# A change to a kernel

A Trainium2 kernel in raw Bass. Each change is traced through the code before it is run; then its result is given, and at the end why.

## The inputs

From the reference program:

~~~python
kernel_name = 'mk_lm_tower_d1_tok_ids4096_r4_dd9431'
~~~

The reference program's inputs, by name, type and shape:

~~~text
x: int32 [2, 2048]
L0_tok_W: float32 [1024, 4100]
L0_tok_b: float32 [1024]
L0_attn_w_qkv: float32 [1536, 1024]
L0_attn_b_qkv: float32 [1536]
L0_attn_w_o: float32 [1024, 1024]
L0_attn_b_o: float32 [1024]
L0_ffn_W_base: float32 [1024, 1024]
L0_ffn_b_base: float32 [1024]
L0_ffn_enc0: float32 [32, 1024]
L0_ffn_enc1: float32 [8, 1024]
L0_ffn_coefs0: float32 [3, 1024, 32]
L0_ffn_coefs1: float32 [3, 1024, 8]
L0_ffn_mask0: bool [3, 1024, 32]
L0_ffn_mask1: bool [3, 1024, 8]
~~~

## The kernel

This version passes the check below. Parts that the changes do not touch are left out, as marked.

~~~python
from contextlib import ExitStack
import numpy as np
import concourse.bass as bass
from concourse import mybir
P = 128
F32 = mybir.dt.float32
F32R = mybir.dt.float32r
BF16 = mybir.dt.bfloat16
I32 = mybir.dt.int32
U8 = mybir.dt.uint8
ALU = mybir.AluOpType
ACT = mybir.ActivationFunctionType
AX = mybir.AxisListType.X
BATCH, SEQ, D, VOCAB, ORDER = 2, 2048, 1024, 1024, 4
HEADS, KV_HEADS, HD = 32, 8, 32
GROUP = HEADS // KV_HEADS
Q_DIM, KV_DIM = HEADS * HD, KV_HEADS * HD
QKV_DIM = Q_DIM + 2 * KV_DIM
EPS = 1e-5
R0, R1, E = 32, 8, 3
R = R0 + R1
SBUF_BYTES = 212832
SCALING = 16.0 / 32.0
DC = D // P
TOKENS = BATCH * SEQ
CT = 512
CHUNKS = TOKENS // CT
TPC = CT // P
QK_TILES = (Q_DIM + KV_DIM) // P
Q_TILES = Q_DIM // P
TILES = TOKENS // P
W_SLOTS = 4
FOUR_EARLY = 2
WR_AT = (SBUF_BYTES - 4 * DC * R - 4 * 7 * P - 4 * 24 * D) // 4
NORM_BEHIND = 3
QT = SEQ // P
QC = SEQ // CT
ALL_HEADS = BATCH * HEADS
GROUPS = ALL_HEADS // GROUP
MASKED = -1e30
K_ROWS, M_ROW = 96, 96
class Steps:
    def __init__(self, eng, sem, base):
        self.eng, self.sem, self.at = eng, sem, base
    def do(self, ins):
        self.at = self.at + 1
        ins.then_inc(self.sem, 1)
        self.eng.wait_ge(self.sem, self.at)
def pass_waits(eng, passed):
    eng.sem_inc(passed, 1)
def stats_at(n):
    return (2, 4, 6, 8) if n == 0 else (0, 2, 4, 6)
def turns_at(n):
    return (6, 8) if n == 0 else (5, 7)
def load_queries(sp, hand, q_hi, q_lo, g, c):
    for r, q in enumerate((q_hi, q_hi, q_lo)):
        rows = q[g * P:(g + 1) * P, c * CT:(c + 1) * CT]
        sp.dma_start(hand.qs[c][r * HD:(r + 1) * HD].bitcast(F32), rows.rearrange("(h d) t -> d h t", d=HD)
                     ).then_inc(hand.q_loaded[c], 16)
def load_keys(sp, dst, strips, g, c, loaded):
    for r, k in enumerate(strips):
        sp.dma_start(dst[r * HD:(r + 1) * HD, c * CT:(c + 1) * CT].bitcast(F32),
                     k[g * HD:(g + 1) * HD, c * CT:(c + 1) * CT]).then_inc(loaded[c], 16)
class Handover:
    def __init__(self, nc, ctx):
        sb = lambda n, s, d: ctx.enter_context(nc.sbuf_tensor(n, s, d))
        sem = lambda n: ctx.enter_context(nc.semaphore(n))
# ... lines 68 to 74 stand in the diff
            self.stats, self.mv = held("stats_c", [P, 2, 6], F32), held("mv_c", [P, 2], F32)
            self.var, self.std, self.rstd = (held(n, [P, 1], F32) for n in ("var_c", "std_c", "rstd_c"))
        sb("small_room", [P, 6 * P], F32)
        with ExitStack() as of_a:
            held = lambda n, s, d: of_a.enter_context(nc.sbuf_tensor(n, s, d))
            self.hbuf = held("hbuf", [P, 2, TPC, D], F32)
        with ExitStack() as of_b:
            held = lambda n, s, d: of_b.enter_context(nc.sbuf_tensor(n, s, d))
            self.qs = [held(f"qs{c}", [P, GROUP, CT], F32R) for c in range(2)]
            self.k_max, self.k_score = held("k_max", [P, SEQ], F32R), held("k_score", [P, SEQ], F32R)
        with ExitStack() as of_prep:
            held = lambda n, s, d: of_prep.enter_context(nc.sbuf_tensor(n, s, d))
            held("below_prep", [P, 6 * D], F32)
            self.cf, self.mkf = held("cf", [P, DC, E, R], F32), held("mkf", [P, DC, E, R], F32)
        with ExitStack() as of_c:
            held = lambda n, s, d: of_c.enter_context(nc.sbuf_tensor(n, s, d))
            self.o_in = held("o_in", [P, 2, 2, DC, P], F32)
            self.w_in = [held(f"w_in{k}", [P, D], F32) for k in range(2)]
            self.h_in = held("h_in", [P, 2, D], F32)
        sb("first_room", [P, 8 * D], F32)
        with ExitStack() as early:
            held = lambda n, s, d: early.enter_context(nc.sbuf_tensor(n, s, d))
            self.four = [held(f"four{c}", [P, D], F32) for c in range(DC)]
            self.base = held("base", [P, DC, D], F32)
            held("below_wr", [P, WR_AT], F32)
            self.wr = held("wr", [P, DC, R], F32)
        self.rot_stored = [sem(f"rot_stored{s}") for s in range(2)]
        self.v_stored = [sem(f"v_stored{t}") for t in range(TPC)]
        self.q_loaded = [sem(f"q_loaded{c}") for c in range(QC)]
        self.k_max_loaded = [sem(f"k_max_loaded{c}") for c in range(QC)]
        self.masks_in, self.masks_done = sem("masks_in"), sem("masks_done")
        self.coefs_in, self.prep = sem("coefs_in"), sem("prep")
        self.four_in = [sem(f"four_in{c}") for c in range(DC)]
        self.stored = [sem(f"stored{s}") for s in range(2)]
        self.recip_stored = sem("recip_stored")
        self.o_loaded = [sem(f"o_loaded{s}") for s in range(2)]
        self.w1_loaded = [sem(f"w1_loaded{s}") for s in range(3)]
def part_a(nc, hand, x_ctx, tables, tok_b, w_qkv_t, b_qk, b_v, rope, h_dram, q_hi, q_lo, k_hi, k_lo, v_dram, ident_in,
           mask_qk, mask_kq, coefs, mask, fourier_t):
    with ExitStack() as ctx:
        sb = lambda n, s, d: ctx.enter_context(nc.sbuf_tensor(n, s, d))
        sem = lambda n: ctx.enter_context(nc.semaphore(n))
        hbuf, ident = hand.hbuf, hand.ident
        sb("four_room", [P, FOUR_EARLY * D], F32)
        w_hi = sb("w_hi", [P, DC, QKV_DIM], F32R)
        w_lo = sb("w_lo", [P, DC, QKV_DIM], F32R)
        x_hi = sb("x_hi", [P, DC, CT], F32R)
        x_lo = sb("x_lo", [P, DC, CT], F32R)
        tab = sb("tab", [P, 2, CT], F32)
        rotation = sb("rotation", [P, 6, CT], F32)
        qf, qsw, qrot = (rotation[:, 2 * k:2 * k + 2, :] for k in range(3))
        rot_hi = sb("rot_hi", [P, 2, CT], F32R)
        rot_lo = sb("rot_lo", [P, 2, CT], F32R)
# ... lines 128 to 142 left out
        qk_ps = ctx.enter_context(nc.psum_tensor("qk_ps", [P, 2, CT], F32))
        v_ps = ctx.enter_context(nc.psum_tensor("v_ps", [P, 2, 512], F32))
        consts = sem("consts")
        w_loaded = [sem(f"w_loaded{s}") for s in range(W_SLOTS)]
        w_hi_done, w_lo_done = sem("w_hi_done"), sem("w_lo_done")
        idx_loaded = sem("idx_loaded")
        gathered = [sem(f"gathered{t}") for t in range(TPC)]
        h_ready, h_stored = sem("h_ready"), [sem(f"h_stored{t}") for t in range(TPC)]
        ln_step, var_ready, std_ready = sem("ln_step"), sem("var_ready"), sem("std_ready")
        norm_ready, xn_ready, tr_ready = sem("norm_ready"), sem("xn_ready"), sem("tr_ready")
        x_hi_done, x_lo_done = sem("x_hi_done"), sem("x_lo_done")
        qk_ready, qf_done = sem("qk_ready"), sem("qf_done")
        rot_step, rot_done = sem("rot_step"), sem("rot_done")
        rhi_done, rlo_done = sem("rhi_done"), sem("rlo_done")
        rot_stored, v_stored = hand.rot_stored, hand.v_stored
        tab_loaded = sem("tab_loaded")
        dve_passed, pool_passed = sem("dve_passed"), sem("pool_passed")
        v_ready, v_done = sem("v_ready"), sem("v_done")
        mk8 = tokb[:, 0:DC * E * R // 4].bitcast(U8).rearrange("p (c e r) -> p c e r", e=E, r=R)
        block = ctx.enter_context(nc.Block())
        LAST = CHUNKS - 1
        @block.sync
        def _(sp):
            sp.dma_start(idx[:], x_ctx).then_inc(idx_loaded, 16)
            sp.dma_start(ident[:], ident_in).then_inc(consts, 16)
            sp.dma_start(tokb[:], tok_b.rearrange("(a d) -> a d", a=1).broadcast_to([P, D])).then_inc(consts, 16)
            sp.dma_start(bqk[:], b_qk).then_inc(consts, 16)
            sp.dma_start(bv[:], b_v.rearrange("(a d) -> a d", a=1).broadcast_to([P, KV_DIM])).then_inc(consts, 16)
            for c in range(DC):
                if c >= W_SLOTS:
                    sp.wait_ge(w_lo_done, c - W_SLOTS + 1)
                sp.dma_start(w_in[c % W_SLOTS], w_qkv_t[c * P:(c + 1) * P, :]).then_inc(w_loaded[c % W_SLOTS], 16)
            sp.dma_start(tab[:], rope[0]).then_inc(tab_loaded, 16)
            def store_h(m, t):
                sp.wait_ge(h_ready, m * TPC + t + 1)
                sp.dma_start(h_dram[m * CT + t * P:m * CT + (t + 1) * P, :], hbuf[:, m % 2, t, :]
                             ).then_inc(h_stored[t], 16)
            def store_rotated(n, f):
                sp.wait_ge(rlo_done, n * QK_TILES + f + 1)
                b, cols = n // QC, slice((n % QC) * CT, (n % QC + 1) * CT)
                hi, lo, row = (q_hi, q_lo, b * Q_DIM + f * P) if f < Q_TILES else \
                    (k_hi, k_lo, b * KV_DIM + (f - Q_TILES) * P)
                for dst, src in ((hi, rot_hi), (lo, rot_lo)):
                    sp.dma_start(dst[row:row + P, cols], src[:, f % 2, :].bitcast(F32)).then_inc(rot_stored[f % 2], 16)
            def store_v(n, t):
                sp.wait_ge(v_done, n * TPC + t + 1)
                sp.dma_start(v_dram[n // QC, :, (n % QC) * TPC + t, :], vt[:, t, :]).then_inc(v_stored[t], 16)
            def attention_operands():
                sp.wait_ge(tr_ready, TILES)
                for s in range(2):
# ... lines 193 to 199 stand in the diff
                        sp.dma_start(dst[:, :, e], a[e].rearrange("(c p) r -> p c r", p=P)).then_inc(hand.coefs_in, 16)
                load_queries(sp, hand, q_hi, q_lo, 0, 1)
                for c in range(1, QC):
                    load_keys(sp, hand.k_max, (k_hi, k_lo, k_hi), 0, c, hand.k_max_loaded)
                for c in range(FOUR_EARLY):
                    sp.dma_start(hand.four[c][:], fourier_t[c * P:(c + 1) * P, :]).then_inc(hand.four_in[c], 16)
            for t in range(TPC):
                store_h(0, t)
            for n in range(CHUNKS):
                if n == LAST:
                    attention_operands()
                for t in range(2):
                    store_v(n, t)
                for f in range(QK_TILES):
                    if n < LAST and f in stats_at(n):
                        store_h(n + 1, stats_at(n).index(f))
                    store_rotated(n, f)
                if n < LAST:
                    sp.wait_ge(rot_done, (n + 1) * QK_TILES)
                    sp.dma_start(tab[:], rope[n + 1]).then_inc(tab_loaded, 16)
                for t in range(2, TPC):
                    store_v(n, t)
            for t in range(TPC):
                sp.wait_ge(h_stored[t], 16 * CHUNKS)
        @block.gpsimd
        def _(pool):
            pool.wait_ge(idx_loaded, 16)
            def gather(m, t, k):
                if k == 0 and m == 1:
                    pool.wait_ge(w_lo_done, DC)
                if k == 0 and m >= 2:
                    pool.wait_ge(tr_ready, (m - 2) * TPC + t + 1)
                if m + k > 0:
                    pool.wait_ge(gathered[t], 16 * (m * ORDER + k))
                pass_waits(pool, pool_passed)
                j = t * ORDER + k
                nc.gpsimd.indirect_dma_start(
                    hbuf[:, m % 2, t, :], None, tables[k], bass.IndirectOffsetOnAxis(ap=idx[:, m, j:j + 1], axis=0),
                    compute_op=ALU.bypass if k == 0 else ALU.add).then_inc(gathered[t], 16)
            for m in range(CHUNKS):
                for together in ((0, 1), (2, 3)) if m < 2 else (range(TPC),):
                    for k in range(ORDER):
                        for t in together:
                            gather(m, t, k)
# ... lines 244 to 250 stand in the diff
            step.do(nc.gpsimd.tensor_tensor(cf[:], cf[:], mkf[:], ALU.mult))
            step.do(nc.gpsimd.tensor_tensor(wr[:], cf[:, :, 0, :], cf[:, :, 1, :], ALU.add))
            step.do(nc.gpsimd.tensor_tensor(wr[:], wr[:], cf[:, :, 2, :], ALU.add))
        @block.scalar
        def _(act):
            for c in range(DC):
                act.wait_ge(w_loaded[c % W_SLOTS], 16 * (c // W_SLOTS + 1))
                nc.scalar.copy(w_hi[:, c, :], w_in[c % W_SLOTS]).then_inc(w_hi_done, 1)
            act.wait_ge(consts, 64)
            def deviation(m, t):
                act.wait_ge(var_ready, m * TPC + t + 1)
                nc.scalar.activation(std[:], var[:], ACT.Sqrt).then_inc(std_ready, 1)
            def normalise(m, t):
                act.wait_ge(norm_ready, m * TPC + t + 1)
                act.wait_ge(h_stored[t], 16 * (m + 1))
                h = hbuf[:, m % 2, t, :]
                nc.scalar.activation(h, h, ACT.Identity, scale=rstd[:, t:t + 1], bias=shift[:, t:t + 1]
                                     ).then_inc(xn_ready, 1)
            def x_high(m, t):
                if m > 0 and t < 2:
                    act.wait_ge(qk_ready, m * QK_TILES)
                if m > 0 and t >= 2:
                    act.wait_ge(v_ready, (m - 1) * TPC + t + 1)
                act.wait_ge(tr_ready, m * TPC + t + 1)
                nc.scalar.copy(x_hi[:, :, t * P:(t + 1) * P], tr_ps[:, t % 2]).then_inc(x_hi_done, 1)
            def add_bias(n, f):
                at = n * QK_TILES + f
                act.wait_ge(qk_ready, at + 1)
                if at >= 2:
                    act.wait_ge(rot_done, at - 1)
                nc.scalar.activation(qf[:, f % 2, :], qk_ps[:, f % 2, :], ACT.Identity,
                                     bias=bqk[:, f:f + 1]).then_inc(qf_done, 1)
            def rot_high(n, f):
                at = n * QK_TILES + f
                act.wait_ge(rot_done, at + 1)
                if at >= 2:
                    act.wait_ge(rot_stored[f % 2], 32 * (at // 2))
                nc.scalar.copy(rot_hi[:, f % 2, :], qrot[:, f % 2, :]).then_inc(rhi_done, 1)
            for t in range(0, TPC, 2):
                for k in range(2):
                    deviation(0, t + k)
                    normalise(0, t + k)
                for k in range(2):
                    x_high(0, t + k)
            for n in range(CHUNKS):
                for f in range(QK_TILES):
                    if f == QK_TILES - 1 and n < LAST:
                        x_high(n + 1, 0)
                        x_high(n + 1, 1)
                    add_bias(n, f)
# ... lines 301 to 315 left out
        def _(dve):
# ... lines 317 to 322 left out
            def layer_norm(m, t):
# ... lines 324 to 327 left out
                nc.vector.tensor_tensor(h, h, tokb[:], ALU.add).then_inc(h_ready, 1)
# ... lines 329 to 333 left out
                nc.vector.tensor_scalar(var[:], mv[:, 1:2], EPS, None, ALU.add).then_inc(var_ready, 1)
# ... lines 335 to 347 left out
            def rotate(n, f):
# ... lines 349 to 358 left out
                nc.vector.tensor_tensor(qrot[:, s, :], qrot[:, s, :], qsw[:, s, :], ALU.add).then_inc(rot_done, 1)
# ... lines 360 to 363 left out
            def values(n, t):
# ... lines 365 to 367 left out
                nc.vector.tensor_tensor(vt[:, t], v_ps[:, t % 2, 0:KV_DIM], bv[:], ALU.add).then_inc(v_done, 1)
# ... lines 369 to 393 left out
        def _(pe):
# ... lines 395 to 401 left out
                    mm = nc.tensor.transpose(tr_ps[:, t % 2, c, :], hbuf[:, m % 2, t, c * P:(c + 1) * P],
                                             ident[:])
                mm.then_inc(tr_ready, 1)
            def queries_keys(n, f):
                at = n * QK_TILES + f
                if f == 0:
                    pe.wait_ge(x_lo_done, (n + 1) * TPC)
                if at >= 2:
                    pe.wait_ge(qf_done, at - 1)
                for c in range(DC):
                    w = (w_hi[:, c, f * P:(f + 1) * P], w_lo[:, c, f * P:(f + 1) * P])
                    x = (x_hi[:, c, :], x_lo[:, c, :])
                    for k, (a, b) in enumerate(((0, 0), (0, 1), (1, 0))):
                        mm = nc.tensor.matmul(qk_ps[:, f % 2, :], w[a], x[b], start=(c == 0 and k == 0),
                                              stop=(c == DC - 1 and k == 2))
                mm.then_inc(qk_ready, 1)
            def values(n, t):
                at = n * TPC + t
                pe.wait_ge(x_lo_done, at + 1)
                if at >= 2:
                    pe.wait_ge(v_done, at - 1)
                for c in range(DC):
                    w = (w_hi[:, c, Q_DIM + KV_DIM:], w_lo[:, c, Q_DIM + KV_DIM:])
                    x = (x_hi[:, c, t * P:(t + 1) * P], x_lo[:, c, t * P:(t + 1) * P])
                    for k, (a, b) in enumerate(((0, 0), (1, 0), (0, 1))):
                        mm = nc.tensor.matmul(v_ps[:, t % 2, 0:KV_DIM], x[b], w[a], start=(c == 0 and k == 0),
                                              stop=(c == DC - 1 and k == 2))
                mm.then_inc(v_ready, 1)
            transpose(0, 0)
            transpose(0, 1)
            pe.wait_ge(w_lo_done, DC)
            values(0, 0)
            values(0, 1)
            transpose(0, 2)
            transpose(0, 3)
            for n in range(CHUNKS):
                if n > 0:
                    values(n, 0)
                    values(n, 1)
                for f in range(QK_TILES):
                    queries_keys(n, f)
                    if n < LAST and f in turns_at(n):
                        transpose(n + 1, turns_at(n).index(f))
                for t in range(2, TPC):
                    values(n, t)
                    if n < LAST:
                        transpose(n + 1, t)
def score_steps():
    return [(c, i) for c in range(QH) for i in [c] + list(range(c))]
def max_units():
# ... lines 452 to 457 stand in the diff
NS, NM = len(STEPS), len(MAXES)
FIRST_OF = [min(s for s, (c, _) in enumerate(STEPS) if c == k) for k in range(QH)]
LAST_OF = [max(s for s, (c, _) in enumerate(STEPS) if c == k) for k in range(QH)]
LAST_OF_ROWS = [LAST_OF[2 * k + 1] for k in range(QC)]
FIRST_OF_ROWS = [FIRST_OF[2 * k] for k in range(QC)]
K_LAST = [max(s for s, (_, i) in enumerate(STEPS) if i // 2 == k) for k in range(QC)]
K_FIRST = [min(s for s, (_, i) in enumerate(STEPS) if i // 2 == k) for k in range(QC)]
SLOTS, SUM_SLOTS = 8, 4
SCORE_SLOTS, MAX_BANKS = 2, 3
LAG = 3
def sum_sets():
    sets = []
    for c in range(QH):
        if c % 2 == 0:
            sets.append((FIRST_OF[c],))
        rest = range(FIRST_OF[c] + 1 - c % 2, LAST_OF[c] + 1)
        sets += [(k, k + 1) for k in rest[::2]]
    return sets
SETS = sum_sets()
SET_OF = [j for j, steps in enumerate(SETS) for s in steps]
DIRECT = [len(SETS) - k for k in (8, 6, 4, 2, 1)]
def unsummed(g, j):
    return g == GROUPS - 1 and j in DIRECT
def sums_made(g, j):
    return g * len(SETS) + sum(not unsummed(g, k) for k in range(j + 1))
LEAD, FIRST_LEAD = 18, 14
TURN_AFTER = 5
FOUR_AT, FOUR_EVERY, DELTA_AT, DELTA_EVERY = 8, 2, 50, 1
W_O_GROUP, DEN_GROUP, DEN_PARTS = 2, 11, 8
DEN_COLS = SEQ * HEADS // P // DEN_PARTS
W_IN, EARLY_W1 = 3, 3
def max_entries():
    ends = [max(n for n, u in enumerate(MAXES) if u[0] == c) for c in range(QC)]
    entries = []
    for n in range(NM):
        for c in range(QC - 1):
            if n == ends[c] + 1 + TURN_AFTER:
                entries.append((n * (NS - 1) // NM, "turn", c))
        entries.append((n * (NS - 1) // NM, "max", n))
    return entries + [(NS - 1, "turn", QC - 1)]
ENTRIES = max_entries()
NE = len(ENTRIES)
AT_STEP = [[n for n, e in enumerate(ENTRIES) if e[0] == k] for k in range(NS)]
TURN_OF = [[n for n, e in enumerate(ENTRIES) if e[1:] == ("turn", c)][0] for c in range(QC)]
K_MAX_LAST = [max(n for n, e in enumerate(ENTRIES) if e[1] == "max" and MAXES[e[2]][1] == k) for k in range(QC)]
LAST_MAX = [max(n for n, u in enumerate(MAXES) if u[0] == c) for c in range(QC)]
def entries_in(s, first, last):
    lead = lambda k: min(FIRST_LEAD + k + k // 3, k + LEAD) if first else k + LEAD
    return [(k // NS, n) for k in range(lead(s), lead(s + 1)) if k < NS or not last for n in AT_STEP[k % NS]]
def load_attended(sp, hand, o_dram, recip_dram, t):
    b, s, cols = t // QT, t % 2, slice((t % QT) * P, (t % QT + 1) * P)
    part = o_dram[b * Q_DIM:(b + 1) * Q_DIM, cols]
    sp.dma_start(hand.o_in[:, s, 0], part.rearrange("(c p) t -> p c t", p=P)).then_inc(hand.o_loaded[s], 16)
    by_head = recip_dram[b * HEADS:(b + 1) * HEADS, cols].rearrange("(c j) t -> j c t", j=P // HD)
    for j in range(P // HD):
        sp.dma_start(hand.o_in[j * HD:(j + 1) * HD, s, 1], by_head[j:j + 1].broadcast_to([HD, DC, P])
                     ).then_inc(hand.o_loaded[s], 16)
def part_b(nc, hand, w0_hi, w0_lo, q_hi, q_lo, k_hi, k_lo, v_dram, o_dram, den_dram, recip_dram, w_o_t, w_base_t,
           w1_dram, enc, fourier_t):
    with ExitStack() as ctx:
        sb = lambda n, s, d: ctx.enter_context(nc.sbuf_tensor(n, s, d))
        sem = lambda n: ctx.enter_context(nc.semaphore(n))
        hand.qs = hand.qs + [sb(f"qs{c}", [P, GROUP, CT], F32R) for c in range(2, QC)]
        qs, k_max, k_score, ident, masks = hand.qs, hand.k_max, hand.k_score, hand.ident, hand.masks
        vs = sb("vs", [P, QT, HD], F32)
        ones = sb("ones", [P, HD], F32)
        mpart = sb("mpart", [P, GROUP * TPC, QC], F32)
        mcol = sb("mcol", [P, GROUP * TPC], F32)
        m_hi = sb("m_hi", [GROUP * TPC, P], F32R)
        m_lo = sb("m_lo", [GROUP * TPC, P], F32R)
        w_raw = sb("w_raw", [P, D], F32)
        den = w_raw[:, 0:SEQ * HEADS // P]
        with ExitStack() as early:
            held = lambda n, rows, d: early.enter_context(nc.sbuf_tensor(n, [rows, D], d))
            enc_sb, tw = held("enc_sb", R, F32), held("tw", R, F32)
            enc_lo, tw_lo = held("enc_lo", R, F32R), held("tw_lo", R, F32R)
            enc3, tw3 = held("enc3", 3 * R, F32R), held("tw3", 3 * R, F32R)
# ... lines 535 to 541 stand in the diff
        slot_ps = [st_ps[:, k].rearrange("p h q -> p (h q)") for k in range(SCORE_SLOTS)]
        q_loaded, k_max_loaded, stored, four_in = hand.q_loaded, hand.k_max_loaded, hand.stored, hand.four_in
        k_score_loaded = [sem(f"k_score_loaded{c}") for c in range(QC)]
        v_loaded = [sem(f"v_loaded{c}") for c in range(QC)]
        ones_done, k_ones_done = sem("ones_done"), sem("k_ones_done")
        enc_in, base_in = sem("enc_in"), [sem(f"base_in{c}") for c in range(DC)]
        enc_hi_done, enc_lo_done, enc_rows = sem("enc_hi_done"), sem("enc_lo_done"), sem("enc_rows")
        tw_ready, tw_done, tw_hi_done = sem("tw_ready"), sem("tw_done"), sem("tw_hi_done")
        tw_lo_done, tw_rows = sem("tw_lo_done"), sem("tw_rows")
        delta_ready, delta_taken = sem("delta_ready"), sem("delta_taken")
        w1_ready, w1_stored = sem("w1_ready"), sem("w1_stored")
        w_raw_in, w0_hi_done, w0_lo_done = sem("w_raw_in"), sem("w0_hi_done"), sem("w0_lo_done")
        den_loaded, den_inverted = sem("den_loaded"), sem("den_inverted")
        max_ready, max_done, max_all = sem("max_ready"), sem("max_done"), sem("max_all")
        m_hi_done, m_rows = sem("m_hi_done"), sem("m_rows")
        st_ready, exp_done = sem("st_ready"), sem("exp_done")
        sum_step, sum_done, batch_done = sem("sum_step"), sem("sum_done"), sem("batch_done")
        od_copied = sem("od_copied")
        LOAD, STORE = 3 * 16, 2 * 16
        block = ctx.enter_context(nc.Block())
        def groups(group):
            for g in range(GROUPS):
                group(g, g == 0, g == GROUPS - 1)
        @block.sync
        def _(sp):
            def load_q(g, c):
                load_queries(sp, hand, q_hi, q_lo, g, c)
            def load_k(dst, g, c, loaded):
                load_keys(sp, dst, (k_hi, k_lo, k_hi), g, c, loaded)
            def load_v(g, c):
                b, h = g // KV_HEADS, g % KV_HEADS
                sp.dma_start(vs[:, c * TPC:(c + 1) * TPC, :],
                             v_dram[b, :, c * TPC:(c + 1) * TPC, h * HD:(h + 1) * HD]).then_inc(v_loaded[c], 16)
            def store(g, c):
                sp.wait_ge(od_copied, g * QH + c + 1)
                sp.dma_start(o_dram[g * P:(g + 1) * P, c * QW:(c + 1) * QW], od_sb[:, c % 2, 0, :]
                             ).then_inc(stored[c % 2], 16)
                sp.dma_start(den_dram[g * GROUP:(g + 1) * GROUP, c * QW:(c + 1) * QW], od_sb[0:P:HD, c % 2, 1, :]
                             ).then_inc(stored[c % 2], 16)
            def send_rows(g, c):
                sp.wait_ge(m_hi_done, g * QC + c + 1)
                for r, m in enumerate((m_hi, m_lo)):
                    if r == 1:
                        sp.wait_ge(max_done, g * NE + TURN_OF[c] + 1)
                    sp.dma_start(qs[c][M_ROW + r:M_ROW + r + 1].bitcast(F32).rearrange("a h (t p) -> a (h t) p", p=P),
                                 m[:].bitcast(F32)).then_inc(m_rows, 16)
            def load_base(c):
                sp.dma_start(hand.base[:, c, :], w_base_t[c * P:(c + 1) * P, :]).then_inc(base_in[c], 16)
            def output_weight(g):
                c = g - W_O_GROUP
                if c == 0:
# ... lines 593 to 609 left out
            def group(g, first, last):
# ... lines 611 to 621 left out
                def next_k_max(c):
                    if not last:
                        sp.wait_ge(max_ready, g * NE + K_MAX_LAST[c] + 1)
                        load_k(k_max, g + 1, c, k_max_loaded)
# ... lines 626 to 701 left out
        def _(pool):
# ... lines 703 to 711 left out
            for c in range(DC):
                pool.wait_ge(base_in[c], 16)
                pool.wait_ge(delta_taken, c + 1)
                nc.gpsimd.tensor_tensor(hand.base[:, c, :], hand.base[:, c, :], hand.four[c][:], ALU.add
# ... lines 716 to 725 left out
            def set_sum(g, j):
                q = sums_made(g, j) - 1
                at = sums[:, q % SUM_SLOTS]
                diagonal = [s for s in SETS[j] if STEPS[s][0] == STEPS[s][1]]
                wide = [(s, k) for s in SETS[j] for k in range(2) if k == 0 or s not in diagonal]
                if q >= SUM_SLOTS:
                    pool.wait_ge(batch_done, last_use[q - SUM_SLOTS] + 1)
                if len(wide) == 1:
                    exp_waited(g, diagonal[0], 1)
                    nc.gpsimd.tensor_tensor(at[:, :, P:QW], probs_of(g, diagonal[0], 0, P),
                                            probs_of(g, diagonal[0], 1, P), ALU.add).then_inc(sum_done, 1)
                    return
                exp_waited(g, *wide[1])
                step.do(nc.gpsimd.tensor_tensor(at, probs_of(g, *wide[0], 0), probs_of(g, *wide[1], 0), ALU.add))
                exp_waited(g, *wide[2])
                step.do(nc.gpsimd.tensor_tensor(at, at, probs_of(g, *wide[2], 0), ALU.add))
                if diagonal:
                    lo, last = P, (diagonal[0], 1)
                else:
                    lo, last = 0, wide[3]
                exp_waited(g, *last)
                nc.gpsimd.tensor_tensor(at[:, :, lo:QW], at[:, :, lo:QW], probs_of(g, *last, lo), ALU.add
                                        ).then_inc(sum_done, 1)
            summed = [(g, j) for g in range(GROUPS) for j in range(len(SETS)) if not unsummed(g, j)]
            last_use = [g * NS + SETS[j][-1] for g, j in summed]
            for g in range(GROUPS):
                for j in range(len(SETS)):
                    if not unsummed(g, j):
                        set_sum(g, j)
        @block.scalar
        def _(act):
            def exps(g, s, half):
                c, i = STEPS[s]
                n, lo = g * NS + s, P if i == c and half == 1 else 0
                act.wait_ge(st_ready, 2 * n + half + 1)
                if half == 0 and n >= SLOTS:
                    g_old, s_old = divmod(n - SLOTS, NS)
                    act.wait_ge(batch_done, n - SLOTS + 1)
                    if not unsummed(g_old, SET_OF[s_old]):
                        act.wait_ge(sum_done, sums_made(g_old, SET_OF[s_old]))
                nc.scalar.activation(probs[:, n % SLOTS, half, :, lo:QW], st_ps[:, half, :, lo:QW], ACT.Exp,
                                     scale=float(HD) ** -0.5).then_inc(exp_done, 1)
            def take(g, c):
                act.wait_ge(batch_done, g * NS + LAST_OF[c] + 1)
                if g * QH + c >= 2:
                    act.wait_ge(stored[c % 2], STORE * (g * (QH // 2) + c // 2))
                nc.scalar.copy(od_sb[:, c % 2], od_ps[:]).then_inc(od_copied, 1)
            def weight_high(c, n):
                cols = slice(n * 512, (n + 1) * 512)
                act.wait_ge(w_raw_in, 16 * (c + 1))
                nc.scalar.copy(w0_hi[:, c, cols], w_raw[:, cols]).then_inc(w0_hi_done, 1)
            def group(g, first, last):
                for s in range(NS):
                    k = s - LAG - 1
                    if k % NS in LAST_OF and not (first and k < 0):
                        take(g if k >= 0 else g - 1, LAST_OF.index(k % NS))
                    for half in range(2):
                        exps(g, s, half)
                    if 0 <= g - W_O_GROUP < DC and s in (8, 10):
                        weight_high(g - W_O_GROUP, (8, 10).index(s))
            act.wait_ge(enc_in, 16)
            nc.scalar.copy(enc3[0:R], enc_sb[:]).then_inc(enc_hi_done, 1)
            act.wait_ge(tw_ready, DC)
            nc.scalar.activation(tw3[0:R], slot_ps[0][0:R, :], ACT.Identity, scale=SCALING).then_inc(tw_hi_done, 1)
            nc.scalar.activation(tw[:], slot_ps[0][0:R, :], ACT.Identity, scale=SCALING).then_inc(tw_done, 1)
            for c in range(DC):
                act.wait_ge(delta_ready, c + 1)
                nc.scalar.copy(hand.four[c][:], slot_ps[(c + 1) % 2]).then_inc(delta_taken, 1)
            groups(group)
            take(GROUPS - 1, QH - 1)
        @block.vector
        def _(dve):
            nc.vector.memset(ones[:], 1.0).then_inc(ones_done, 1)
            def row_max(g, n, unit):
                c, kc, t, heads = MAXES[unit]
                e, w = g * NE + n, CT if kc < c else (t + 1) * P
                rows = slice(heads[0] * TPC + t, heads[-1] * TPC + t + 1, TPC)
                scored = mx_ps[:, e % MAX_BANKS, 0:len(heads) * w].rearrange("p (h w) -> p h w", w=w)
# ... lines 804 to 810 stand in the diff
            def maxima_rows(g, n, c):
                e = g * NE + n
                mt_ps = mx_ps[0:GROUP * TPC, e % MAX_BANKS, 0:P]
                dve.wait_ge(max_ready, e + 1)
                if g * QC + c > 0:
                    dve.wait_ge(m_rows, 32 * (g * QC + c))
                nc.vector.tensor_scalar(m_hi[:], mt_ps, -1.0, None, ALU.mult).then_inc(m_hi_done, 1)
                dve.wait_ge(m_hi_done, g * QC + c + 1)
                nc.vector.scalar_tensor_tensor(m_lo[:], mt_ps, -1.0, m_hi[:].bitcast(F32),
                                               ALU.mult, ALU.subtract).then_inc(max_done, 1)
            def take(g, n):
                _, what, which = ENTRIES[n]
                if what == "max":
                    row_max(g, n, which)
                else:
                    maxima_rows(g, n, which)
            def weight_low(c, n):
                cols = slice(n * 512, (n + 1) * 512)
                dve.wait_ge(w0_hi_done, 2 * c + n + 1)
                nc.vector.tensor_tensor(w0_lo[:, c, cols], w_raw[:, cols], w0_hi[:, c, cols].bitcast(F32), ALU.subtract
                                        ).then_inc(w0_lo_done, 1)
            def group(g, first, last):
                for s in range(NS):
                    for more, n in entries_in(s, first, last):
                        take(g + more, n)
                    if 0 <= g - W_O_GROUP < DC and s in (12, 14):
                        weight_low(g - W_O_GROUP, (12, 14).index(s))
                    if g == DEN_GROUP + 1 and s % 4 == 3 and s // 4 < DEN_PARTS:
                        part = den[:, s // 4 * DEN_COLS:(s // 4 + 1) * DEN_COLS]
                        dve.wait_ge(den_loaded, 16)
                        nc.vector.reciprocal(part, part).then_inc(den_inverted, 1)
            for k in range(FIRST_LEAD):
                for n in AT_STEP[k]:
                    take(0, n)
# ... lines 845 to 864 stand in the diff
            def turn(g, e, c):
                pe.wait_ge(max_all, g * QC + c + 1)
                nc.tensor.transpose(mx_ps[0:GROUP * TPC, e % MAX_BANKS, 0:P], mcol[:], ident[:]).then_inc(max_ready, 1)
            def give(g, n):
                _, what, which = ENTRIES[n]
                e = g * NE + n
                if e >= MAX_BANKS:
                    pe.wait_ge(max_done, e - (MAX_BANKS - 1))
                if what == "max":
                    row_scores(g, e, which)
                else:
                    turn(g, e, which)
            def scores(g, s, half):
                c, i = STEPS[s]
                n, kt, diagonal = g * NS + s, 2 * i + half, i == c
                lo = P if diagonal and half == 1 else 0
                if s in FIRST_OF_ROWS and half == 0:
                    pe.wait_ge(m_rows, 32 * (g * QC + FIRST_OF_ROWS.index(s) + 1))
                if s in K_FIRST and half == 0:
                    pe.wait_ge(k_score_loaded[i // 2], LOAD * (g + 1))
                if n > 0:
                    pe.wait_ge(exp_done, 2 * n + half - 1)
                elif half == 0:
                    pe.wait_ge(delta_taken, DC)
                    pe.wait_ge(k_ones_done, 1)
                    pe.wait_ge(ones_done, 1)
                at = c % 2 * QW
                for h in range(0, GROUP, 2):
                    out = st_ps[:, half, h:h + 2, :]
                    mm = nc.tensor.matmul(out[:, :, lo:QW], k_score[0:M_ROW + 2, kt * P:(kt + 1) * P],
                                          qs[c // 2][0:M_ROW + 2, h:h + 2, at + lo:at + QW], start=True,
                                          stop=not diagonal)
                    if diagonal:
                        mm = nc.tensor.matmul(out[:, :, lo:lo + P], ident_m, mkq, start=False, stop=True)
                mm.then_inc(st_ready, 1)
            def values(g, s):
                c, i = STEPS[s]
                n = g * NS + s
                if s in K_FIRST:
                    pe.wait_ge(v_loaded[i // 2], 16 * (g + 1))
                if s in FIRST_OF and g * QH + c > 0:
                    pe.wait_ge(od_copied, g * QH + c)
                for k in range(2):
                    lo = P if i == c and k == 1 else 0
                    for h in range(GROUP):
                        mm = nc.tensor.matmul(od_ps[h * HD:(h + 1) * HD, 0, lo:QW], vs[:, 2 * i + k, :],
                                              probs[:, n % SLOTS, k, h, lo:QW], start=s in FIRST_OF and k == 0,
                                              stop=False)
                return mm
            def denominators(g, s):
# ... lines 915 to 980 left out
            for j, n in enumerate(upfront):
# ... lines 982 to 990 left out
def part_c(nc, hand, w0_hi, w0_lo, o_dram, den_dram, recip_dram, h_dram, w1_dram, b_o, b_base, out):
    with ExitStack() as ctx:
        sb = lambda n, s, d: ctx.enter_context(nc.sbuf_tensor(n, s, d))
# ... lines 994 to 1026 left out
        def _(sp):
# ... lines 1028 to 1038 left out
            sp.dma_start(bo[:], b_o.rearrange("(a d) -> a d", a=1).broadcast_to([P, D])).then_inc(bo_in, 16)
            load_w1(2)
            load_h(1)
            sp.dma_start(bb[:], b_base.rearrange("(a d) -> a d", a=1).broadcast_to([P, D])).then_inc(bb_in, 16)
# ... lines 1043 to 1067 left out
        def _(pool):
            pool.wait_ge(bo_in, 16)
            for t in range(TILES):
                pool.wait_ge(h_loaded[t % 2], 16 * (t // 2 + 1))
                nc.gpsimd.tensor_tensor(h_in[:, t % 2, :], h_in[:, t % 2, :], bo[:], ALU.add).then_inc(hb_done, 1)
# ... lines 1073 to 1075 left out
                nc.gpsimd.tensor_tensor(h1[:, t % 2, :], h1[:, t % 2, :], bb[:], ALU.add).then_inc(h1b_done, 1)
# ... lines 1077 to 1105 left out
        def _(dve):
# ... lines 1107 to 1119 left out
            def normalised(t):
# ... lines 1121 to 1127 left out
                nc.vector.tensor_tensor(h1[:, s, :], out_ps(t)[:], h_in[:, s, :], ALU.add).then_inc(h1_done, 1)
# ... lines 1129 to 1134 left out
                nc.vector.tensor_scalar(var[:], mv[:, 1:2], EPS, None, ALU.add).then_inc(var_ready, 1)
# ... lines 1136 to 1141 left out
            def finished(t):
                dve.wait_ge(f_ready, t + 1)
                dve.wait_ge(h1b_done, t + 1)
                nc.vector.tensor_tensor(h1[:, t % 2, :], f_ps[:], h1[:, t % 2, :], ALU.add).then_inc(out_done, 1)
# ... lines 1146 to 1170 left out
        def _(pe):
            def product(into, x, l):
                for c in range(DC):
                    for k, (a, b) in enumerate(((0, 0), (0, 1), (1, 0))):
# ... lines 1175 to 1207 left out
def build(nc, x_ctx, t0, t1, t2, t3, tok_b, w_qkv_t, b_qk, b_v, w_o_t, b_o, w_base_t, b_base, enc, coefs, mask,
          rope, fourier_t, ident, mask_qk, mask_kq, out):
# ... lines 1210 to 1220 left out
    with ExitStack() as ctx:
        hand = Handover(nc, ctx)
        part_a(nc, hand, x_ctx, (t0, t1, t2, t3), tok_b, w_qkv_t, b_qk, b_v, rope, h_dram, q_hi, q_lo, k_hi, k_lo, v_dram,
               ident, mask_qk, mask_kq, coefs, mask, fourier_t)
# ... lines 1225 to 1228 left out
def rope_table():
# ... lines 1230 to 1235 left out
    tab = tab.reshape(P, 2, QC, CT).transpose(2, 0, 1, 3)
    return np.ascontiguousarray(np.concatenate([tab] * BATCH)).astype(np.float32)
def fourier_matrix_t():
    n = D
    o = np.arange(n)
    rows = np.zeros((n, n))
    rows[0] = 1.0 / np.sqrt(n)
    f = np.arange(1, (n - 1) // 2 + 1)
    ang = 2.0 * np.pi * ((f[:, None] * o[None, :]) % n) / n
    rows[1:2 * len(f):2] = np.sqrt(2.0 / n) * np.cos(ang)
    rows[2:2 * len(f) + 1:2] = np.sqrt(2.0 / n) * np.sin(ang)
    rows[n - 1] = np.where(o % 2 == 0, 1.0, -1.0) / np.sqrt(n)
    return rows.astype(np.float32)
def kernel(**inputs):
# ... lines 1250 to 1260 left out
    arrays.update({
# ... lines 1262 to 1275 left out
        "mask_qk": np.where(order[None, :] > order[:, None], MASKED, 0.0).astype(np.float32),
        "mask_kq": np.where(order[None, :] < order[:, None], MASKED, 0.0).astype(np.float32),
# ... lines 1278 to 1288 left out
~~~

## The check

Each version is built for the chip and then run in the instruction-level simulator with its race detector on. The run must end, and the outputs must be finite and agree with the reference within bounds. A version can fail by a data race, a semaphore race, a deadlock, NaN or inf, wrong values, a read of memory that it has not written, or a refusal by the build. The simulator fills memory that was never written with NaN and refuses most reads of bytes that still belong to an earlier tile. The race detector takes semaphore waits and drains, with what follows from them, as order. Queue order serves between TensorE's matmuls and transposes, except in the row-tile case below; on another engine it does not order a compute instruction's write after an earlier compute instruction's read, whatever the distance. It also counts as data races, when nothing orders them, two engines on one PSUM bank and 32-partition quadrant, reads included; two matmuls from different row tiles of one tiling mode into one bank and quadrant; and two Pool instructions in which different Q7 cores both read or both write the same 16 partitions, the cores being counted from each operand's start partition. A wait on an engine's compute instruction covers its earlier compute instructions. Most reads of SBUF or PSUM bytes last written under another tensor's name are refused, padding included.

## Change 1, to the kernel above

~~~diff
--- before.py
+++ after.py
@@ -68,7 +68,7 @@
         self.ident = sb("ident", [P, P], F32)
         with ExitStack() as of_b:
             held = lambda n, s, d: of_b.enter_context(nc.sbuf_tensor(n, s, d))
-            self.consts_in, self.masks = held("consts_in", [P, 4, P], F32), held("masks", [P, 4, P], BF16)
+            self.consts_in, self.masks = held("consts_in", [P, 4, P], F32), held("masks", [P, 7, P], BF16)
         with ExitStack() as of_c:
             held = lambda n, s, d: of_c.enter_context(nc.sbuf_tensor(n, s, d))
             self.den = held("den", [P, SEQ * HEADS // P], F32)
@@ -193,7 +193,7 @@
                     sp.wait_ge(rot_stored[s], 16 * LAST * QK_TILES)
                 load_queries(sp, hand, q_hi, q_lo, 0, 0)
                 load_keys(sp, hand.k_max, (k_hi, k_lo, k_hi), 0, 0, hand.k_max_loaded)
-                for j, a in enumerate((ident_in, mask_qk, mask_kq, mask_kq)):
+                for j, a in enumerate((ident_in, mask_kq, mask_kq, mask_qk)):
                     sp.dma_start(hand.consts_in[:, j, :], a).then_inc(hand.masks_in, 16)
                 for e in range(E):
                     for dst, a in ((hand.cf, coefs), (mk8, mask)):
@@ -244,7 +244,9 @@
             for t in range(TPC):
                 pool.wait_ge(gathered[t], 16 * CHUNKS * ORDER)
             pool.wait_ge(hand.masks_in, 64)
-            nc.gpsimd.tensor_copy(hand.masks[:], hand.consts_in[:]).then_inc(hand.masks_done, 1)
+            nc.gpsimd.tensor_copy(hand.masks[:, 0:3], hand.consts_in[:, 0:3]).then_inc(hand.masks_done, 1)
+            nc.gpsimd.tensor_copy(hand.masks[:, 6], hand.consts_in[:, 3]).then_inc(hand.masks_done, 1)
+            nc.gpsimd.memset(hand.masks[:, 3:6], 0.0).then_inc(hand.masks_done, 1)
             cf, mkf, wr, step = hand.cf, hand.mkf, hand.wr, Steps(pool, hand.prep, 0)
             pool.wait_ge(hand.coefs_in, 16 * 2 * E)
             step.do(nc.gpsimd.tensor_copy(mkf[:], mk8))
@@ -452,6 +454,9 @@
     heads_of = lambda diagonal, t: GROUP // (t + 1) if diagonal and t < 2 else 1
     return [(c, kc, t, range(h, h + heads_of(kc == c, t))) for c in range(QC) for kc in range(c + 1)
             for t in range(TPC) for h in range(0, GROUP, heads_of(kc == c, t))]
+def masked_late(unit):
+    c, kc, t, heads = unit
+    return kc == c and len(heads) == 1
 QW = CT // 2
 QH = SEQ // QW
 STEPS, MAXES = score_steps(), max_units()
@@ -535,7 +540,7 @@
         probs = sb("probs", [P, SLOTS, 2, GROUP, QW], F32)
         sums = sb("sums", [P, SUM_SLOTS, GROUP, QW], F32)
         od_sb = sb("od_sb", [P, 2, 2, QW], F32)
-        ident_m, mqk, mkq = masks[:, 0, :], masks[:, 1, :], masks[:, 2:4, :]
+        ident_m, mqk, mkq = masks[:, 0, :], masks[:, 6, :], masks[:, 1:3, :]
         st_ps = ctx.enter_context(nc.psum_tensor("st_ps", [P, SCORE_SLOTS, GROUP, QW], F32))
         mx_ps = ctx.enter_context(nc.psum_tensor("mx_ps", [P, MAX_BANKS, CT], F32))
         od_ps = ctx.enter_context(nc.psum_tensor("od_ps", [P, 2, QW], F32))
@@ -804,7 +809,12 @@
                 dve.wait_ge(max_ready, e + 1)
                 if unit - 1 in LAST_MAX or (unit == 0 and g > 0):
                     dve.wait_ge(max_all, g * QC + c)
-                nc.vector.tensor_reduce(mpart[:, rows, kc], scored, AX, ALU.max).then_inc(max_done, 1)
+                if masked_late(MAXES[unit]):
+                    over = masks[:, 6 - t:7].rearrange("p b w -> p (b w)")
+                    nc.vector.scalar_tensor_tensor(scored[:, 0], scored[:, 0], 0.0, over, ALU.add, ALU.add,
+                                                   accum_out=mpart[:, rows, kc]).then_inc(max_done, 1)
+                else:
+                    nc.vector.tensor_reduce(mpart[:, rows, kc], scored, AX, ALU.max).then_inc(max_done, 1)
                 if unit in LAST_MAX:
                     dve.wait_ge(max_done, e + 1)
                     nc.vector.tensor_reduce(mcol[:], mpart[:, :, 0:c + 1], AX, ALU.max).then_inc(max_all, 1)
@@ -845,20 +855,20 @@
             groups(group)
         @block.tensor
         def _(pe):
-            pe.wait_ge(hand.masks_done, 1)
+            pe.wait_ge(hand.masks_done, 3)
             def row_scores(g, e, unit):
                 c, kc, t, heads = MAXES[unit]
                 if t == 0 and heads[0] == 0 and kc == 0:
                     pe.wait_ge(q_loaded[c], LOAD * (g + 1))
                 if t == 0 and heads[0] == 0 and kc == c:
                     pe.wait_ge(k_max_loaded[c], LOAD * (g + 1))
-                diagonal = kc == c
+                diagonal, late = kc == c, masked_late(MAXES[unit])
                 w, many = (t + 1) * P if diagonal else CT, len(heads)
                 out = mx_ps[:, e % MAX_BANKS, 0:many * w].rearrange("p (h w) -> p h w", w=w)
                 for j, h in enumerate(heads):
                     mm = nc.tensor.matmul(out[:, j], qs[c][0:K_ROWS, h, t * P:(t + 1) * P],
-                                          k_max[0:K_ROWS, kc * CT:kc * CT + w], start=j == 0, stop=not diagonal)
-                if diagonal:
+                                          k_max[0:K_ROWS, kc * CT:kc * CT + w], start=j == 0, stop=late or not diagonal)
+                if diagonal and not late:
                     over = mqk.rearrange("p (h w) -> p h w", h=1).broadcast_to([P, many, P])
                     mm = nc.tensor.matmul(out[:, :, w - P:w], ident_m, over, start=False, stop=True)
                 mm.then_inc(max_ready, 1)
~~~

### Trace

1. The diff, hunk by hunk.
 - Hunk 1: `masks` in `Handover` grows from `[P, 4, P]` to `[P, 7, P]` BF16.
 - Hunk 2: `consts_in` slots are now ident, mask_kq, mask_kq, mask_qk; still four DMAs, `masks_in` 64.
 - Hunk 3: Pool makes three writes (blocks 0:3, block 6, zeros in 3:6), each adding 1 to `masks_done`.
 - Hunk 4: new `masked_late(unit)`: diagonal and one head.
 - Hunk 5: `mqk` is block 6, `mkq` blocks 1:3.
 - Hunk 6: late units use a VectorE `scalar_tensor_tensor` that writes `mx_ps` and an accumulator output into `mpart`.
 - Hunk 7: PE waits for `masks_done` 3; late units skip the mask matmul and stop the group on the score matmul.

2. Hunk 1, space. Which bytes does `masks` occupy? `ident` takes 512 bytes per partition. Inside `of_b`, `consts_in` takes 4·128·4 = 2048 and `masks` now 7·128·2 = 1792, so the pair ends 3840 bytes after `ident`. That stack is then closed, and `den` with small statistics reuses the place. After it comes `sb("small_room", [P, 6 * P], F32)`, 6·128·4 = 3072 bytes, which holds the place for good. Before the change the pair took 2048 + 1024 = 3072, exactly the room. `WR_AT` subtracts `4 * 7 * P` = 3584 = 512 + 3072, which agrees. The room was not enlarged.

3. So `masks` runs 768 bytes past `small_room`. Blocks of 256 bytes start at 2048: block 3 ends at 3072, and blocks 4, 5 and 6 lie at 3072..3840. The next allocations, each made at the start of what follows `small_room`, are `hbuf`, then (its stack closed) `qs0`, then `below_prep`, then `o_in`. Blocks 4 to 6 therefore share bytes with the first 768 bytes of `hbuf` slot 0 and of `qs[0]`. For `qs[0]`, F32R `[P, 4, 512]`, that is head 0, columns 0 to 191.

4. Does the `hbuf` overlap hurt? Pool waits `pool.wait_ge(hand.masks_in, 64)`. Those DMAs are issued by SP after `sp.wait_ge(tr_ready, TILES)`, so every transpose that reads `hbuf` is over, and the gathers are over by the `gathered` waits. The normalised rows of slot 0 are dead by then. No conflict there.

5. Does the `qs[0]` overlap hurt? `attention_operands` issues `load_queries(sp, hand, q_hi, q_lo, 0, 0)` before the constant DMAs. Three DMAs write `hand.qs[0]` partitions 0..31, 32..63 and 64..95, each incrementing `q_loaded[0]` by 16. Pool then executes `memset(hand.masks[:, 3:6], 0.0)` and the copy to `masks[:, 6]`, over all 128 partitions. Blocks 4 and 5 cover columns 0..127 of head 0, block 6 columns 128..191.

6. Is there an order between them? Pool's printed waits right before these writes are `gathered[t]` and `masks_in` 64. None is on `q_loaded[0]`. The constant DMAs follow the query DMAs on SP's queue, but the Trainium skill's page on DMA says two DMAs through one engine are not ordered in their writes, and that a completion semaphore is the order an author has. A possible rescue is the strongly ordered increment on each SDMA engine. DMA writes of `qs[0]` and Pool writes of `masks` hit the same bytes, with no Pool wait on `q_loaded[0]`: likely a write-write race.

7. The later consequences follow either way. `row_scores` reads `qs[c][0:K_ROWS, h, ...]` after `q_loaded[0]` 48, and also reads block 6 as `mqk`. Both cannot hold: whichever write came last, the other tensor's read meets bytes of another name, or clobbered values. For unit t = 0, c = 0, the matmul reads `qs[0]` head 0 columns 0..127, exactly blocks 4 and 5, and then `mqk` in block 6. Later `load_q` for the next group would overwrite block 6 as well.

8. Hunk 2 and 3, contents and neighbours. `masks` 0:3 gets ident, mkq, mkq and block 6 gets mqk, which match the new slices. The three Pool writes use disjoint blocks and each core keeps its own partitions. PE waits 3, and all three increments come from Pool. `consts_in` at 0..2048 stays within the room. This closes.

9. Hunk 6, shapes. Late means t = 2 or 3, since `heads_of` gives 4 and 2 for t = 0 and 1. For t = 2, `masks[:, 4:7]` flattens to 384 columns, equal to w; for t = 3, `masks[:, 3:7]` gives 512. `scored[:, 0]` is `[P, w]` in one PSUM bank, F32 output, with one PSUM and one SBUF input. `mpart[:, rows, kc]` has one element per partition. The operands fit the engine.

10. Does the accumulator give a maximum? Both ALU ops are `ALU.add`, and no `ALU.max` remains in this branch. The Trainium skill does not say which op reduces an accumulator output of this instruction. If it is a sum, rows of chunk c = 0, t = 2 get about -1e30 times the masked count, the negated row enters the scores, and `Exp` overflows to inf. This would come after the race, in the first group.

11. Hunk 7, PE flags and banks. A late unit has one head, so its single matmul has start and stop both true. Bank reuse waits on `max_done`, incremented by the new instruction once per entry, so the count is unchanged, and the in-place PSUM write is followed by PE only after that wait.

12. Weighing. The Pool mask writes over `qs[0]` against the query DMAs come first, while part A is ending, and no printed wait of Pool is on `q_loaded[0]`. The refused read in step 7 and the overflow in step 10 come later. The forecast is a data race, with a stale-name read the next likeliest report.

Verdict before the run: it fails with a data race (chance of passing: 3 in 100).

### Result

The version read memory that it had not written, or went out of bounds.

~~~text
RuntimeError: Attempt to read data for sbuf tensor qs0 (id: 17) accessed memory that's potentially conflicting with
  - masks (line 70, 
~~~

## Trying a fix

Steps 3 and 7 found it: `masks`, at line 70 of the cut message, runs 768 bytes past `small_room` into `qs0`, whose read is refused. Both constants must fit 3072 bytes; sharing the key mask does that without moving allocations. Step 10's sum is mended too.

~~~diff
--- before.py
+++ after.py
@@ -69,5 +69,5 @@
         with ExitStack() as of_b:
             held = lambda n, s, d: of_b.enter_context(nc.sbuf_tensor(n, s, d))
-            self.consts_in, self.masks = held("consts_in", [P, 4, P], F32), held("masks", [P, 7, P], BF16)
+            self.consts_in, self.masks = held("consts_in", [P, 3, P], F32), held("masks", [P, 6, P], BF16)
         with ExitStack() as of_c:
             held = lambda n, s, d: of_c.enter_context(nc.sbuf_tensor(n, s, d))
@@ -194,5 +194,5 @@
                 load_queries(sp, hand, q_hi, q_lo, 0, 0)
                 load_keys(sp, hand.k_max, (k_hi, k_lo, k_hi), 0, 0, hand.k_max_loaded)
-                for j, a in enumerate((ident_in, mask_kq, mask_kq, mask_qk)):
+                for j, a in enumerate((ident_in, mask_kq, mask_qk)):
                     sp.dma_start(hand.consts_in[:, j, :], a).then_inc(hand.masks_in, 16)
                 for e in range(E):
@@ -244,8 +244,8 @@
             for t in range(TPC):
                 pool.wait_ge(gathered[t], 16 * CHUNKS * ORDER)
-            pool.wait_ge(hand.masks_in, 64)
-            nc.gpsimd.tensor_copy(hand.masks[:, 0:3], hand.consts_in[:, 0:3]).then_inc(hand.masks_done, 1)
-            nc.gpsimd.tensor_copy(hand.masks[:, 6], hand.consts_in[:, 3]).then_inc(hand.masks_done, 1)
-            nc.gpsimd.memset(hand.masks[:, 3:6], 0.0).then_inc(hand.masks_done, 1)
+            pool.wait_ge(hand.masks_in, 48)
+            nc.gpsimd.tensor_copy(hand.masks[:, 0:2], hand.consts_in[:, 0:2]).then_inc(hand.masks_done, 1)
+            nc.gpsimd.tensor_copy(hand.masks[:, 5], hand.consts_in[:, 2]).then_inc(hand.masks_done, 1)
+            nc.gpsimd.memset(hand.masks[:, 2:5], 0.0).then_inc(hand.masks_done, 1)
             cf, mkf, wr, step = hand.cf, hand.mkf, hand.wr, Steps(pool, hand.prep, 0)
             pool.wait_ge(hand.coefs_in, 16 * 2 * E)
@@ -541,5 +541,5 @@
         sums = sb("sums", [P, SUM_SLOTS, GROUP, QW], F32)
         od_sb = sb("od_sb", [P, 2, 2, QW], F32)
-        ident_m, mqk, mkq = masks[:, 0, :], masks[:, 6, :], masks[:, 1:3, :]
+        ident_m, mqk, mkq = masks[:, 0, :], masks[:, 5, :], masks[:, 1:2, :].broadcast_to([P, 2, P])
         st_ps = ctx.enter_context(nc.psum_tensor("st_ps", [P, SCORE_SLOTS, GROUP, QW], F32))
         mx_ps = ctx.enter_context(nc.psum_tensor("mx_ps", [P, MAX_BANKS, CT], F32))
@@ -559,4 +559,5 @@
         den_loaded, den_inverted = sem("den_loaded"), sem("den_inverted")
         max_ready, max_done, max_all = sem("max_ready"), sem("max_done"), sem("max_all")
+        late_added = sem("late_added")
         m_hi_done, m_rows = sem("m_hi_done"), sem("m_rows")
         st_ready, exp_done = sem("st_ready"), sem("exp_done")
@@ -802,4 +803,5 @@
         def _(dve):
             nc.vector.memset(ones[:], 1.0).then_inc(ones_done, 1)
+            late_step = Steps(dve, late_added, 0)
             def row_max(g, n, unit):
                 c, kc, t, heads = MAXES[unit]
@@ -811,9 +813,8 @@
                     dve.wait_ge(max_all, g * QC + c)
                 if masked_late(MAXES[unit]):
-                    over = masks[:, 6 - t:7].rearrange("p b w -> p (b w)")
-                    nc.vector.scalar_tensor_tensor(scored[:, 0], scored[:, 0], 0.0, over, ALU.add, ALU.add,
-                                                   accum_out=mpart[:, rows, kc]).then_inc(max_done, 1)
-                else:
-                    nc.vector.tensor_reduce(mpart[:, rows, kc], scored, AX, ALU.max).then_inc(max_done, 1)
+                    over = masks[:, 5 - t:6].rearrange("p b w -> p (b w)")
+                    late_step.do(nc.vector.scalar_tensor_tensor(scored[:, 0], scored[:, 0], 0.0, over,
+                                                                ALU.add, ALU.add))
+                nc.vector.tensor_reduce(mpart[:, rows, kc], scored, AX, ALU.max).then_inc(max_done, 1)
                 if unit in LAST_MAX:
                     dve.wait_ge(max_done, e + 1)
~~~

`consts_in` takes 1536 bytes and `masks` 1536, together 3072, so `qs0` is clear; three DMAs give `masks_in` 48. The late add completes through `late_added` before `ALU.max` reads the bank, and `max_done` still rises once per entry. Remaining risks are the zero-step `mkq` view in the score matmul, a left-out use of the old block numbers, and the added semaphore. All look small. Chance of passing: 88 in 100.

The patched version passed the check.

The run confirms that two packed constants of 1536 bytes clear the overlap; it was not run on a chip. This cures the fault. It gives up the fused accumulator: each late unit now takes two VectorE instructions with a wait between. No run tested that hunk alone, so step 10's sum is unproven. "Both constants must fit 3072 bytes" holds only while the room stays.

## Why change 1 failed

The rule is in the check's text: most reads of bytes last written under another tensor's name are refused. Before the change, `consts_in` and the four-block `masks` took 2048 + 1024 = 3072 bytes, exactly what `small_room` keeps, so the next tenant began where they ended. With seven blocks they took 3840 bytes, and the last 768 were also the start of `qs0`.

A chip would be harmed: one set of bytes cannot hold queries and masks, and reloading `qs[0]` for later groups would destroy blocks still in use.

The trace in hindsight. Steps 2, 3 and 7 reached the overlap, and step 7 the refused read. Step 12 went wrong in the ranking: "The Pool mask writes over `qs[0]` against the query DMAs come first". It assumed that the writes were unordered and would be reported before the refusal, without asking which report is certain. `pe.wait_ge(hand.masks_done, 3)` and the `q_loaded[c]` wait put both writes before the matmuls, so whichever landed last, a read of `qs0` or of `mqk` meets the other name. The message shows no race.

Step 10's doubt about `accum_out` with two `ALU.add` ops was not tested. The patched version does not have that form: it adds the mask first, waits on `late_added`, and then takes the maximum with `tensor_reduce` and `ALU.max`.

To carry over. When a tensor grows inside a closed allocation scope that a fixed filler such as `small_room` stands for, add the scope's bytes against the filler and find the next tenant. If both tenants are written first, with their writes ordered, and the shared bytes are then read under both names, expect the refused read under this checker whichever write lands last.
